# A change to a kernel

A Trainium2 kernel in raw Bass. Each change is traced through the code before it is run; then its result is given, and at the end why.

## The inputs

From the reference program:

~~~python
kernel_name = 'mk_gnn_resnorm_d1_gnn_r32_455fe7'
~~~

The reference program's inputs, by name, type and shape:

~~~text
x: float32 [3125, 128]
src: int32 [53125]
dst: int32 [53125]
L0_gnn_W1: float32 [128, 256]
L0_gnn_as1: float32 [4, 64]
L0_gnn_ad1: float32 [4, 64]
L0_gnn_b1: float32 [256]
L0_gnn_s1W: float32 [128, 256]
L0_gnn_s1b: float32 [256]
L0_gnn_W2: float32 [256, 256]
L0_gnn_as2: float32 [4, 64]
L0_gnn_ad2: float32 [4, 64]
L0_gnn_b2: float32 [256]
L0_gnn_s2W: float32 [256, 256]
L0_gnn_s2b: float32 [256]
L0_gnn_W3: float32 [256, 768]
L0_gnn_as3: float32 [6, 128]
L0_gnn_ad3: float32 [6, 128]
L0_gnn_b3: float32 [128]
L0_gnn_s3W: float32 [256, 128]
L0_gnn_s3b: float32 [128]
~~~

## The kernel

This version passes the check below. Parts that the changes do not touch are left out, as marked.

~~~python
from contextlib import ExitStack
import numpy as np
import concourse.bass as bass
from concourse import mybir
F32 = mybir.dt.float32
I32 = mybir.dt.int32
ALU = mybir.AluOpType
ACT = mybir.ActivationFunctionType
AX = mybir.AxisListType
P = 128
N = 3125
NB = -(-N // P)
NP = NB * P
E = 53125
TILES = 416
TG = 104
NG4 = TILES // TG
W = 32
GT = P // W
BN = W - 1
CUTS = 544
CG = 68
NG8 = CUTS // CG
BIG = 1.0e30
SLOPE = 0.2
EPS = 1e-5
D_OUT = 128
# ... lines 28 to 45 left out
def three_layers(tiles):
    layers = []
    for number, (D, H, C, CT) in enumerate(((128, 4, 64, 16), (256, 4, 64, 16), (256, 6, 128, 8))):
        layers.append(Layer(number, D, H, C, CT, tiles, list(layers)))
    return layers
LAYERS = three_layers(TILES)
LAYERS_CUT = three_layers(CUTS)
def wide(ap, axis, shape):
    return ap.unsqueeze(axis).broadcast_to(shape)
def build(nc, x, src, dst, params, out):
    ctx = ExitStack()
    with ctx:
        sems = {}
        def sem(name):
            if name not in sems:
                sems[name] = ctx.enter_context(nc.semaphore(name))
            return sems[name]
        def sb(name, shape, dt=F32):
            return ctx.enter_context(nc.sbuf_tensor(name, shape, dt))
        table = [nc.dram_tensor(f"table{l.number}", (NP, l.ROW), F32, kind="Internal").ap() for l in LAYERS]
        dtable = [nc.dram_tensor(f"dtable{l.number}", (NP, l.H), F32, kind="Internal").ap() for l in LAYERS]
        masks_d = nc.dram_tensor("masks_d", (CUTS, 257), F32, kind="Internal").ap()
        rows_d = nc.dram_tensor("rows_d", (TILES, 2 * P), F32, kind="Internal").ap()
        joins_d = nc.dram_tensor("joins_d", (2, CUTS), F32, kind="Internal").ap()
        acc = sb("acc", [P, 12 * NP])
# ... lines 71 to 78 left out
        iota = sb("iota", [P, W])
        spare = sb("spare", [1, 34], I32)
        ones = sb("ones", [1, P])
        vw = sb("vw", [P, 5 * 12])
        arena = sb("arena", [P, 4768])
        used = [0]
        def carve(shape, dt=F32):
            size = int(np.prod(shape[1:]))
            a = arena[0:shape[0], used[0]:used[0] + size]
            used[0] += size
            assert used[0] <= 4768, used[0]
            if len(shape) == 3:
                a = a.rearrange("p (a b) -> p a b", b=shape[2])
            return a
# ... lines 93 to 136 left out
        ps = [ctx.enter_context(nc.psum_tensor(f"ps{i}", [P, 512], F32)) for i in range(8)]
        def g_rows(l):
            t = acc[:, 8 * NP:8 * NP + 2 * l.CT * l.ROW] if l.number == 1 else ring[:, 0:2 * l.CT * l.ROW]
            return t.rearrange("p (s c) -> p s c", c=l.ROW)
        def sums(l):
            return acc[:, 0:l.Q * NP].rearrange("p (q n) -> p q n", n=NP)
# ... lines 143 to 146 left out
        def prep(k, width=512, dt=F32):
            a = ring[0:TG, k * 512:k * 512 + NG4 * (width // 4)]
            if dt is I32:
                a = a.bitcast(I32)
            return a.rearrange("p (g e) -> p g e", g=NG4)
        srcR, dstR = prep(0, dt=I32), prep(1, dt=I32)
        srcF, dstF, lastR = prep(2), prep(3), prep(4)
        mt = prep(5, width=4 * 257)
        rows4 = acc[0:1, 8 * NP:8 * NP + 4 * TILES].rearrange("p (k t) -> p k t", t=TILES)
        dstE = ring[:, 3600:3600 + TILES]
        iotaI = ring[:, 4032:4032 + W].bitcast(I32)
        tail = 12 * NP - 5632
        wofs, aofs, o = [], [], tail
        for l in LAYERS:
            wofs.append(o)
            o += l.ND * l.HC
        for l in LAYERS:
            aofs.append(o)
            o += 2 * l.HC
        prod = acc[:, o:o + 768]
        assert o + 768 <= 12 * NP
        def vvec(l):
            o = (0, 12, 36)[l.number]
            return vw[:, o:o + l.ND * 2 * l.H].rearrange("p (d h) -> p d h", h=2 * l.H)
        used[0] = 8 * NP
        def cut_carve(shape, dt=F32):
            size = int(np.prod(shape[1:]))
            a = acc[0:shape[0], used[0]:used[0] + size]
            used[0] += size
            assert used[0] <= 12 * NP, used[0]
            if dt is I32:
                a = a.bitcast(I32)
            if len(shape) == 3:
                a = a.rearrange("p (a b) -> p a b", b=shape[2])
            return a
        cutR = cut_carve([CG, NG8, 2 * P])
        cutS, cutD = cutR[:, :, 0:P], cutR[:, :, P:2 * P]
        cutN = cut_carve([CG, NG8, P])
        cutL = cut_carve([CG, NG8, P])
        cutX = cut_carve([CG, NG8, P])
        cutM = cut_carve([CG, NG8, 257])
        cutE = cut_carve([P, CUTS])
        cut4 = cut_carve([1, 4, CUTS])
        cutB = cut_carve([P, TILES])
        cutT = cut_carve([P, TILES])
        bound = cut_carve([P, 1])
        boundI = cut_carve([P, 1], I32)
        listI = cut_carve([P, TILES], I32)
        numI = cut_carve([CG, NG8], I32)
        num = cut_carve([CG, NG8])
        fromT = cut_carve([CG, NG8])
        fromI = cut_carve([CG, NG8], I32)
        low = cut_carve([CG, NG8])
        high = cut_carve([CG, NG8])
        firstF = cut_carve([1, TILES])
        squares = cut_carve([P, P])
        block = ctx.enter_context(nc.Block())
        CREDIT = {"turned": 8, "turned_used": 8, "turned_copied": 8, "expo_ready": 2, "summed": 32,
                  "window": 8, "merged": 8, "row_out0": 16, "row_out1": 16, "scores_out": 2,
                  "block_done": 2, "heads_done": 2, "skip_done": 2, "row_scored": 2, "x_copied": 2, "rows0": 16, "rows1": 16}
        def after(name, count):
            return CREDIT.get(name, 0) + count
        def give(eng, *names):
            for name in names:
                eng.sem_inc(sem(name), CREDIT[name])
        def give_dma(eng, at, *names):
            for k, name in enumerate(names):
                eng.dma_start(spare[0:1, at + 8 * k:at + 8 * k + 8],
                              src[0:8].unsqueeze(0)).then_inc(sem(name), CREDIT[name])
        def hold(eng, name):
            eng.sem_inc(sem("held_" + name), 1)
        def chunks(eng, l, chunk):
            half = l.CHUNKS // 2
            chunk(0, 0, 0, True)
            chunk(1, 0, 1, True)
            with eng.Fori(1, half - 1) as i:
                chunk(2 * i, i, 0, True)
                chunk(2 * i + 1, i, 1, True)
            chunk(l.CHUNKS - 2, half - 1, 0, True)
            chunk(l.CHUNKS - 1, half - 1, 1, False)
        def first_chunk(c):
            return isinstance(c, int) and c == 0
        def following(c, pair, par):
            return c + 1, pair + par, 1 - par
        def blocks(eng, block_of):
            with eng.Fori(0, NB // 2) as i:
                block_of(2 * i, i, 0)
                block_of(2 * i + 1, i, 1)
            block_of(NB - 1, NB // 2, 0)
        STEP_SLOTS = {
            16: {"pe": (0, 2, 4, 5, 7, 9, 11), "dve": (0, 1, 5, 6, 8, 10, 12), "act": (1, 3, 9, 10, 12)},
            8: {"pe": (0, 1, 3, 4, 5, 6), "dve": (0, 3, 4, 5, 6, 7), "act": (1, 5, 6, 7)},
        }
        ACT_LAG, DVE_LAG = 1, 2
        def due(engine, CT, t):
            return [k for k, at in enumerate(STEP_SLOTS[CT][engine]) if at == t]
        def bases(eng, l, c, lag=0):
            _, values = nc.values_load_multi_w_load_instructions(
                baseI[0:1, bass.ds(c * l.CT + DVE_LAG - lag, l.CT)], engines=[eng.engine], min_val=0, max_val=N,
                skip_runtime_bounds_check_because="destinations are node numbers")
            return values
        PAIRS = (NB - NB // 2, NB // 2)
        DEPS = (11, 11, 17)
        def lm_of(l, par):
            return lm[:, par, 0:l.CT * 2 * l.H].rearrange("p (t k) -> p t k", k=2 * l.H)
        def pairs_before(l, c, g):
            return l.group0 // 2 + c * (l.GROUPS // 2) + g // 2
        def agg_done(eng, l):
            eng.wait_ge(sem("window"), after("window", 2 * (l.tile0 + l.tiles)))
            eng.wait_ge(sem("merged"), after("merged", 2 * (l.tile0 + l.tiles)))
        def either(eng, layers, cut):
            eng.wait_ge(sem("cut_known"), 1)
            _, (cut_needed,) = nc.values_load_multi_w_load_instructions(
                spare[0:1, 32:33], engines=[eng.engine], min_val=0, max_val=1,
                skip_runtime_bounds_check_because="the flag is 0 or 1")
            with eng.If(cut_needed > 0):
                cut(eng)
                layers(LAYERS_CUT)
            with eng.Else():
                layers(LAYERS)
        def cut_sp(sp):
            sp.wait_ge(sem("cut_masks"), 1)
            sp.dma_start(masks_d.rearrange("(g p) c -> p g c", p=CG), cutM).then_inc(sem("cut_out"), 16)
            sp.wait_ge(sem("cut_dst"), 2)
            sp.dma_start(cut4[:, 0, :], cutE[P - 1:P, :]).then_inc(sem("cut_lasts"), 16)
            sp.wait_ge(sem("cut_joins"), 1)
            sp.dma_start(joins_d.unsqueeze(0), cut4[:, 2:4, :]).then_inc(sem("cut_out"), 16)
            sp.wait_ge(sem("cut_out"), 32)
            sp.wait_ge(sem("cut_ready"), 1)
        def cut_pool(pool):
            pool.iota(boundI, pattern=[[0, 1]], base=BN, channel_multiplier=BN).then_inc(sem("cut_iota"), 1)
            pool.iota(listI, pattern=[[1, TILES]], base=0, channel_multiplier=0).then_inc(sem("cut_iota"), 1)
            pool.iota(numI, pattern=[[CG, NG8]], base=0, channel_multiplier=1).then_inc(sem("cut_iota"), 1)
            pool.wait_ge(sem("cut_from"), 1)
            hold(pool, "pool")
            for g in range(NG8):
                pool.indirect_dma_start(out=cutR[:, g, :], out_offset=None, in_=rows_d,
                                        in_offset=bass.IndirectOffsetOnAxis(ap=fromI[:, g:g + 1], axis=0)
                                        ).then_inc(sem("cut_rows"), 16)
            pool.wait_ge(sem("cut_ready"), 1)
        def cut_act(act):
            act.wait_ge(sem("cut_ready"), 1)
        def cut_pe(pe):
            pe.wait_ge(sem("cut_first"), 1)
            nc.tensor.matmul(ps[0][:, 0:TILES], lhsT=ones[0:1, :], rhs=firstF, start=True, stop=True).then_inc(sem("cut_spread"), 1)
            pe.wait_ge(sem("cut_begun"), 1)
            nc.tensor.matmul(ps[1][:, 0:TILES], lhsT=squares, rhs=cutB, start=True, stop=True).then_inc(sem("cut_counted"), 1)
            half = CG * (NG8 - 1)
            for k, (name, rows) in enumerate((("cut_edges", cutD), ("cut_edges", cutS), ("cut_last", cutL))):
                pe.wait_ge(sem(name), 1)
                for g in range(NG8):
                    at = ps[2 + k][:, g * CG:(g + 1) * CG] if g < NG8 - 1 else ps[5 + k][:, 0:CG]
                    nc.tensor.transpose(at, rows[:, g, :], ident[0:CG, 0:CG]).then_inc(sem("cut_turned"), 1)
            pe.wait_ge(sem("cut_dst"), 2)
            nc.tensor.matmul(ps[0][:, 0:half], lhsT=ones[0:1, :], rhs=cutE[0:1, 0:half], start=True, stop=True).then_inc(sem("cut_firsts"), 1)
            nc.tensor.matmul(ps[1][:, 0:CG], lhsT=ones[0:1, :], rhs=cutE[0:1, half:CUTS], start=True, stop=True).then_inc(sem("cut_firsts"), 1)
            pe.wait_ge(sem("cut_ready"), 1)
        def cut_v(v):
            step = [0]
            def link(ins):
                step[0] += 1
                ins.then_inc(sem("cut_step"), 1)
                v.wait_ge(sem("cut_step"), step[0])
            v.tensor_copy(firstF, baseI[:, DVE_LAG:DVE_LAG + TILES]).then_inc(sem("cut_first"), 1)
            v.wait_ge(sem("cut_iota"), 3)
            link(v.memset(squares, 1.0))
            link(v.tensor_copy(bound, boundI))
            link(v.tensor_copy(num, numI))
            link(v.tensor_copy(cutT, listI))
            v.wait_ge(sem("cut_spread"), 1)
            v.tensor_scalar(cutB, ps[0][:, 0:TILES], bound, None, ALU.is_ge).then_inc(sem("cut_begun"), 1)
            v.wait_ge(sem("cut_counted"), 1)
            link(v.tensor_tensor(cutT, cutT, ps[1][:, 0:TILES], ALU.add))
            for g in range(NG8):
                link(v.tensor_scalar(cutB[0:CG, :], cutT[0:CG, :], num[:, g:g + 1], None, ALU.is_le))
                link(v.tensor_reduce(fromT[:, g:g + 1], cutB[0:CG, :], axis=AX.X, op=ALU.add))
            link(v.tensor_scalar(fromT, fromT, -1.0, None, ALU.add))
            v.tensor_copy(fromI, fromT).then_inc(sem("cut_from"), 1)
            link(v.tensor_tensor(high, num, fromT, ALU.subtract))
            link(v.tensor_scalar(low, high, float(BN), -1.0, ALU.mult, ALU.add))
            link(v.tensor_scalar(high, low, float(BN), None, ALU.add))
            link(v.tensor_scalar(low, low, float(N), None, ALU.min))
            lows, highs = wide(low, 2, [CG, NG8, P]), wide(high, 2, [CG, NG8, P])
            v.wait_ge(sem("cut_rows"), 16 * NG8)
            link(v.tensor_tensor(cutN, cutD, lows, ALU.is_le))
            link(v.tensor_tensor(cutX, cutD, highs, ALU.is_gt))
            link(v.tensor_tensor(cutN, cutN, cutX, ALU.add))
            link(v.tensor_tensor(cutD, cutD, lows, ALU.max))
            link(v.tensor_tensor(cutD, cutD, highs, ALU.min))
            link(v.tensor_tensor(cutX, cutD, cutS, ALU.subtract))
            link(v.tensor_tensor(cutX, cutX, cutN, ALU.mult))
            v.tensor_tensor(cutS, cutS, cutX, ALU.add).then_inc(sem("cut_edges"), 1)
            link(v.memset(cutL[:, :, P - 1:P], 1.0))
            link(v.tensor_tensor(cutL[:, :, 0:P - 1], cutD[:, :, 0:P - 1], cutD[:, :, 1:P], ALU.not_equal))
            link(v.memset(cutM[:, :, 0:1], -BIG))
            link(v.memset(cutM[:, :, P:P + 1], -BIG))
            link(v.tensor_scalar(cutM[:, :, 1:P], cutL[:, :, 0:P - 1], -BIG, None, ALU.mult))
            link(v.tensor_tensor(cutM[:, :, P + 1:2 * P + 1], cutD, cutD[:, :, 0:1].broadcast_to([CG, NG8, P]), ALU.not_equal))
            v.tensor_scalar(cutM[:, :, P + 1:2 * P + 1], cutM[:, :, P + 1:2 * P + 1], -BIG, None, ALU.mult).then_inc(sem("cut_masks"), 1)
            v.scalar_tensor_tensor(out=cutL, in0=cutN, scalar=2.0, in1=cutL, op0=ALU.mult, op1=ALU.add).then_inc(sem("cut_last"), 1)
            v.wait_ge(sem("cut_turned"), 3 * NG8)
            half = CG * (NG8 - 1)
            v.tensor_copy(cutE[:, 0:half], ps[2][:, 0:half]).then_inc(sem("cut_dst"), 1)
            v.tensor_copy(cutE[:, half:CUTS], ps[5][:, 0:CG]).then_inc(sem("cut_dst"), 1)
            link(v.tensor_copy(idx[:, 0:half], ps[3][:, 0:half]))
            link(v.tensor_copy(idx[:, half:CUTS], ps[6][:, 0:CG]))
            link(v.tensor_copy(lastE[:, 0:half], ps[4][:, 0:half]))
            link(v.tensor_copy(lastE[:, half:CUTS], ps[7][:, 0:CG]))
            v.wait_ge(sem("cut_firsts"), 2)
            link(v.tensor_tensor(dloc[:, 0:half], cutE[:, 0:half], ps[0][:, 0:half], ALU.subtract))
            link(v.tensor_tensor(dloc[:, half:CUTS], cutE[:, half:CUTS], ps[1][:, 0:CG], ALU.subtract))
            link(v.tensor_copy(baseI[:, DVE_LAG:DVE_LAG + CUTS], cutE[0:1, :]))
            v.wait_ge(sem("cut_lasts"), 16)
            link(v.memset(cut4[:, 2, 0:1], 1.0))
            link(v.tensor_tensor(cut4[:, 2, 1:CUTS], cutE[0:1, 1:CUTS], cut4[:, 0, 0:CUTS - 1], ALU.not_equal))
            link(v.tensor_tensor(cut4[:, 1, :], cutE[0:1, :], cut4[:, 0, :], ALU.not_equal))
            link(v.tensor_tensor(cut4[:, 3, :], cut4[:, 1, :], cut4[:, 2, :], ALU.add))
            v.tensor_scalar(cut4[:, 2:4, :], cut4[:, 2:4, :], -BIG, None, ALU.mult).then_inc(sem("cut_joins"), 1)
            v.wait_ge(sem("cut_joins"), 1)
            v.sem_inc(sem("cut_ready"), 1)
        @block.sync
        def _(sp):
            give_dma(sp, 0, "row_out0", "row_out1")
            sp.wait_ge(sem("pad_set"), 2)
            for rows, arr in ((srcR, src), (dstR, dst)):
                whole = 3 * TG * P
                left = E - whole
                sp.dma_start(rows[:, 0:3, :], arr[0:whole].rearrange("(g p e) -> p g e", g=3, p=TG)).then_inc(sem("edges_in"), 16)
                sp.dma_start(rows[0:left // P, 3, :], arr[whole:whole + left // P * P].rearrange("(p e) -> p e", e=P)).then_inc(sem("edges_in"), 16)
                sp.dma_start(rows[left // P:left // P + 1, 3, 0:left % P],
                             arr[whole + left // P * P:E].rearrange("(p e) -> p e", p=1)).then_inc(sem("edges_in"), 16)
            for l, o, a in zip(LAYERS, wofs, aofs):
                p = params[l.number]
                sp.dma_start(acc[:, o:o + l.ND * l.HC].rearrange("p (d c) -> p d c", c=l.HC),
                             p["W"].rearrange("(d p) c -> p d c", p=P)).then_inc(sem("weights_in"), 16)
                for k, name in enumerate(("as", "ad")):
                    row = p[name].rearrange("h c -> (h c)").unsqueeze(0).broadcast_to([P, l.HC])
                    sp.dma_start(acc[:, a + k * l.HC:a + (k + 1) * l.HC], row).then_inc(sem("weights_in"), 16)
            sp.wait_ge(sem("src_float"), 1)
            sp.wait_ge(sem("dst_float"), 1)
            for k, rows in enumerate((srcF, dstF)):
                sp.dma_start(rows_d[:, k * P:(k + 1) * P].rearrange("(g p) e -> p g e", p=TG), rows).then_inc(sem("edges_out"), 16)
            sp.wait_ge(sem("masks_made"), 3)
            sp.dma_start(masks_d[0:TILES, :].rearrange("(g p) c -> p g c", p=TG), mt).then_inc(sem("masks_out"), 16)
            sp.wait_ge(sem("joins_made"), 1)
            sp.dma_start(joins_d[:, 0:TILES].unsqueeze(0), rows4[:, 2:4, :]).then_inc(sem("masks_out"), 16)
            def load_tile_scores(l, c, pair, par):
                first = bases(sp, l, c)
                g1 = l.group0 + c * l.GROUPS
                n1 = l.chunk0 + c + 1
                sp.wait_ge(sem("turned_used"), after("turned_used", g1 - l.GROUPS))
# ... lines 398 to 410 left out
            def load_block(l, k, pair, par):
                eb = NB * l.number + k
                sp.wait_ge(sem("block_done"), after("block_done", eb + 1 - 2))
                hold(sp, "sp")
                sp.dma_start(xin[:, par, 0:l.ROW], table[l.number][bass.ds(k * P, P), :]).then_inc(sem(f"block_in{par}"), 16)
                sp.dma_start(bin_[:, par, 0:l.H], dtable[l.number][bass.ds(k * P, P), :]).then_inc(sem(f"block_in{par}"), 16)
                sp.dma_start(x0[:, par, :], table[0][bass.ds(k * P, P), 0:P]).then_inc(sem(f"block_in{par}"), 16)
            def store_rows(s, k, pair, par):
                l = LAYERS[s]
                sp.wait_ge(sem("scores_out"), after("scores_out", 2 * (NB * s + k + 1)))
                hold(sp, "sp")
                sp.dma_start(table[s][bass.ds(k * P, P), :], xo[:, par, 0:l.ROW]).then_inc(sem(f"row_out{par}"), 16)
                sp.dma_start(dtable[s][bass.ds(k * P, P), :], bo[:, par, 0:l.H]).then_inc(sem(f"row_out{par}"), 16)
            def store_out(k, par, rows):
                sp.wait_ge(sem("block_done"), after("block_done", NB * 2 + k + 1))
                hold(sp, "sp")
                sp.dma_start(out[bass.ds(k * P, rows), :], xo[0:rows, par, 0:P]).then_inc(sem(f"out{par}"), 16)
            def load_input(k, pair, par, rows=P):
                sp.wait_ge(sem(f"row_out{par}"), after(f"row_out{par}", 32 * pair))
                hold(sp, "sp")
                sp.dma_start(xo[0:rows, par, 0:P], x[bass.ds(k * P, rows), :]).then_inc(sem(f"input{par}"), 16)
# ... lines 432 to 452 left out
                    def chunk(c, pair, par, more):
                        if more:
                            load_tile_scores(l, *following(c, pair, par))
# ... lines 456 to 459 left out
                                 p["W"].rearrange("(d p) c -> p d c", p=P)).then_inc(sem("wts_in"), 16)
# ... lines 461 to 485 left out
        def _(pool):
# ... lines 487 to 498 left out
            def layers(plan):
                for l in plan:
# ... lines 501 to 505 left out
                    def gather(c, pair, par, more):
                        n = l.chunk0 + c
                        T = l.tile0 + c * l.CT
# ... lines 509 to 512 left out
                        for t in range(l.CT):
                            pool.wait_ge(sem("summed"), after("summed", T - 2 * l.CT + t + 1))
                            hold(pool, "pool")
                            pool.indirect_dma_start(
                                out=rows[:, par * l.CT + t, :], out_offset=None, in_=table[s],
                                in_offset=bass.IndirectOffsetOnAxis(ap=islot[:, par, t:t + 1], axis=0)
                            ).then_inc(sem(f"rows{par}"), 16)
# ... lines 520 to 522 left out
                    def copy_block(k, pair, par):
                        eb = NB * s + k
                        pool.wait_ge(sem("heads_done"), after("heads_done", eb))
                        hold(pool, "pool")
                        pool.tensor_copy(ab[:, 0:l.Q // 2 * P].rearrange("p (q n) -> p q n", n=P),
                                         sums(l)[:, 0:l.Q // 2, bass.ds(k * P, P)]).then_inc(sem("half_copied"), 1)
# ... lines 529 to 531 left out
        def _(act):
            give(act, "turned_copied", "window", "x_copied")
            def rows_turned(s, k, pair, par):
                l = LAYERS[s]
                tb = NB * s + k
                act.wait_ge(sem("row_turned"), tb + 1)
                act.wait_ge(sem("row_scored"), after("row_scored", tb))
                nc.scalar.activation(xoT[:, 0:l.D], ps[5][:, 0:l.D], ACT.Copy).then_inc(sem("row_copied"), 1)
            blocks(act, lambda k, pair, par: rows_turned(0, k, pair, par))
            def layers(plan):
                for l in plan:
                    s = l.number
                    HT = l.HT
# ... lines 545 to 568 left out
                    def window(T, t, at):
                        z = ps[t % 4]
                        act.wait_ge(sem("summed"), after("summed", T + 1))
                        act.wait_ge(sem("window"), after("window", 2 * T))
                        hold(act, "act")
                        nc.scalar.activation(sums(l)[:, :, bass.ds(at + 1, W - 1)],
                                             z[:, 0:l.QW].rearrange("p (q w) -> p q w", w=W)[:, :, 1:W],
                                             ACT.Copy).then_inc(sem("window"), 1)
                        nc.scalar.activation(dm[0:2 * l.H, bass.ds(at + 1, W - 1)], z[0:2 * l.H, 417:417 + W - 1],
                                             ACT.Copy).then_inc(sem("window"), 1)
                    def chunk(c, pair, par, more):
                        first = bases(act, l, c, ACT_LAG)
                        for t in range(l.CT):
                            if not (first_chunk(c) and t < ACT_LAG):
                                window(l.tile0 + c * l.CT + t - ACT_LAG, (t - ACT_LAG) % l.CT, first[t])
                            if more:
                                for k in due("act", l.CT, t):
                                    score_step(k, *following(c, pair, par))
                        if not more:
                            last = bases(act, l, l.CHUNKS - 1)
                            window(l.tile0 + l.tiles - 1, l.CT - 1, last[-1])
# ... lines 590 to 615 left out
        def _(pe):
# ... lines 617 to 625 left out
            nc.tensor.matmul(ps[6][0:1, 0:TILES], lhsT=ident[:, P - 1:P], rhs=dstE, start=True, stop=True).then_inc(sem("firsts"), 1)
            pe.wait_ge(sem("vectors"), 10)
            def row_scores(s, k, pair, par):
                l = LAYERS[s]
# ... lines 630 to 644 left out
            def layers(plan):
                for l in plan:
                    s, H, CT, HT = l.number, l.H, l.CT, l.HT
                    rows = g_rows(l)
                    def turn(c, g):
                        gg = l.group0 + c * l.GROUPS + g
                        pe.wait_ge(sem("turned_copied"), after("turned_copied", pairs_before(l, c, g)))
                        for k in range(2):
                            pe.wait_ge(sem("onehot_a"), gg + k + 1)
                            nc.tensor.transpose(ps[4][:, k * P:k * P + P], one_a[:, k, :], ident[:, :]).then_inc(sem("turned"), 1)
                    def expand(c, pair, par, g):
                        gg = l.group0 + c * l.GROUPS + g
                        if g % 2 == 0:
                            pe.wait_ge(sem("turned_copied"), after("turned_copied", pairs_before(l, c, g) + 1))
                        if g == 0:
                            pe.wait_ge(sem(f"bwin{par}"), l.slot0 + 16 * CT * (pair + 1))
                        nc.tensor.matmul(ps[5][:, g * GT * H:(g + 1) * GT * H], lhsT=one_t[:, g % 2, :],
                                         rhs=bblk[:, par, g * GT * H:(g + 1) * GT * H], start=True, stop=True).then_inc(sem("turned_used"), 1)
# ... lines 663 to 670 left out
                            if step < half:
                                turn(c, 2 * step)
                        elif step == half + 1:
                            pe.wait_ge(sem("scored"), n + 1)
                            hold(pe, "pe")
                            nc.tensor.transpose(ps[6][0:HT, 0:P], scl[:, 0:HT], ident[:, :]).then_inc(sem("score_turned"), 1)
                        elif step == half + 2:
                            pe.wait_ge(sem("segmax"), n + 1)
                            hold(pe, "pe")
                            nc.tensor.transpose(ps[7][0:1, 0:HT], mseg[0:HT, 0:1], ident[0:HT, 0:HT]).then_inc(sem("ends"), 1)
                            nc.tensor.transpose(ps[7][0:1, 128:128 + HT], mseg[0:HT, P - 1:P], ident[0:HT, 0:HT]).then_inc(sem("ends"), 1)
                        elif step == half + 3:
                            pe.wait_ge(sem("running"), n + 1)
                            nc.tensor.matmul(ps[7][0:HT, 256:257], lhsT=rrow[:, 0:HT], rhs=ones[0:1, 0:1], start=True, stop=True).then_inc(sem("spread"), 1)
                            pe.wait_ge(sem("factor"), n + 1)
                            nc.tensor.matmul(ps[7][:, 384:384 + HT], lhsT=ones[0:1, :], rhs=frow[:, 0:HT], start=True, stop=True).then_inc(sem("spread"), 1)
                        else:
                            pe.wait_ge(sem("wT"), n + 1)
                            hold(pe, "pe")
                            nc.tensor.transpose(ps[7][:, 0:HT], mrun[0:HT, :], ident[0:HT, 0:HT]).then_inc(sem("weights_turned"), 1)
                            nc.tensor.transpose(ps[6][:, 128:128 + HT], wT[0:HT, :], ident[0:HT, 0:HT]).then_inc(sem("weights_turned"), 1)
                    for k in range(steps):
                        score_step(k, 0, 0, 0)
                    def chunk(c, pair, par, more):
                        for t in range(CT):
                            T = l.tile0 + c * CT + t
                            g = t // GT
                            z = ps[t % 4]
                            pe.wait_ge(sem("weighted"), T + 1)
                            if t == 0:
                                pe.wait_ge(sem("weights"), 2 * (l.chunk0 + c + 1))
                                pe.wait_ge(sem("last_max"), l.chunk0 + c + 1)
                            pe.wait_ge(sem("window"), after("window", 2 * (T - 3)))
                            pe.wait_ge(sem("merged"), after("merged", 2 * (T - 3)))
                            w = sw[:, g % 2, t % GT * H * W:(t % GT + 1) * H * W]
                            for d in range(l.ND):
                                nc.tensor.matmul(z[:, d * H * W:(d + 1) * H * W], lhsT=rows[:, par * CT + t, d * P:(d + 1) * P],
                                                 rhs=w, start=True, stop=True)
                            nc.tensor.matmul(z[0:2 * H, 416:416 + W], lhsT=lm[:, par, t * 2 * H:(t + 1) * 2 * H],
                                             rhs=one_b[:, g % 2, t % GT * W:(t % GT + 1) * W], start=True, stop=True).then_inc(sem("summed"), 1)
                            if more:
                                for k in due("pe", CT, t):
                                    score_step(k, *following(c, pair, par))
                    chunks(pe, l, chunk)
                    agg_done(pe, l)
                    pe.wait_ge(sem("wts_in"), 64 * (s + 1))
                    Wv = wts[:, 0:l.ND * l.HC].rearrange("p (d c) -> p d c", c=l.HC)
                    sWv = wts[:, l.ND * l.HC:l.ND * (l.HC + l.OUT)].rearrange("p (d c) -> p d c", c=l.OUT)
                    def finish_block(k, pair, par):
                        eb = NB * s + k
                        pe.wait_ge(sem(f"block_in{par}"), 48 * (PAIRS[par] * s + pair + 1))
                        pe.wait_ge(sem("x_copied"), after("x_copied", eb))
                        for d in range(l.ND):
                            last = nc.tensor.transpose(ps[4][:, d * P:(d + 1) * P], xin[:, par, d * P:(d + 1) * P], ident[:, :])
                        last.then_inc(sem("x_turned"), 1)
                        pe.wait_ge(sem("dm_copied"), eb + 1)
                        hold(pe, "pe")
                        nc.tensor.transpose(ps[6][:, 0:2 * H], dmb[0:2 * H, :], ident[0:2 * H, 0:2 * H]).then_inc(sem("dm_turned"), 1)
                        pe.wait_ge(sem("half_copied"), 2 * (eb + 1))
                        pe.wait_ge(sem("block_done"), after("block_done", eb))
                        for h in range(H):
                            at = h * l.C
                            for d in range(l.ND):
                                last = nc.tensor.matmul(ps[at // 512][:, at % 512:at % 512 + l.C], lhsT=ab[:, (d * H + h) * P:(d * H + h + 1) * P],
                                                        rhs=Wv[:, d, at:at + l.C], start=d == 0, stop=d == l.ND - 1)
                        last.then_inc(sem("heads_done"), 1)
                        pe.wait_ge(sem("x_copied"), after("x_copied", eb + 1))
                        for at in range(0, l.HC, 512):
                            n = min(512, l.HC - at)
                            for d in range(l.ND):
                                nc.tensor.matmul(ps[2 + at // 512][:, 0:n], lhsT=xT[:, d * P:(d + 1) * P], rhs=Wv[:, d, at:at + n],
                                                 start=d == 0, stop=d == l.ND - 1)
                        for d in range(l.ND):
                            last = nc.tensor.matmul(ps[1][:, 256:256 + l.OUT], lhsT=xT[:, d * P:(d + 1) * P], rhs=sWv[:, d, :],
                                                    start=d == 0, stop=d == l.ND - 1)
                        last.then_inc(sem("skip_done"), 1)
                        if s < 2:
                            row_scores(s + 1, k, pair, par)
                    blocks(pe, finish_block)
            either(pe, layers, cut_pe)
        @block.vector
        def _(v):
            step = [0]
            def link(ins):
                step[0] += 1
                ins.then_inc(sem("prep_step"), 1)
                v.wait_ge(sem("prep_step"), step[0])
            give(v, "expo_ready", "merged", "scores_out", "block_done")
            v.memset(srcR[:, 3, :], 0).then_inc(sem("pad_set"), 1)
            v.memset(dstR[:, 3, :], N).then_inc(sem("pad_set"), 1)
            v.memset(ones[:, :], 1.0).then_inc(sem("ones"), 1)
            v.memset(vrow[:, :], 0.0)
            v.memset(arow[:, :], -BIG)
            link(v.memset(urow[:, :], 0.0))
            v.wait_ge(sem("edges_in"), 96)
            v.tensor_copy(dstF, dstR).then_inc(sem("dst_float"), 1)
            v.tensor_copy(srcF, srcR).then_inc(sem("src_float"), 1)
            v.wait_ge(sem("dst_float"), 1)
            link(v.memset(lastR[:, :, P - 1:P], 1.0))
            v.tensor_tensor(lastR[:, :, 0:P - 1], dstF[:, :, 0:P - 1], dstF[:, :, 1:P], ALU.not_equal).then_inc(sem("last_made"), 1)
            v.memset(mt[:, :, 0:1], -BIG).then_inc(sem("masks_made"), 1)
            v.memset(mt[:, :, P:P + 1], -BIG).then_inc(sem("masks_made"), 1)
            link(v.tensor_tensor(mt[:, :, P + 1:2 * P + 1], dstF, dstF[:, :, 0:1].broadcast_to([TG, NG4, P]), ALU.not_equal))
            link(v.tensor_scalar(mt[:, :, P + 1:2 * P + 1], mt[:, :, P + 1:2 * P + 1], -BIG, None, ALU.mult))
            v.wait_ge(sem("last_made"), 1)
            v.tensor_scalar(mt[:, :, 1:P], lastR[:, :, 0:P - 1], -BIG, None, ALU.mult).then_inc(sem("masks_made"), 1)
            v.wait_ge(sem("iota"), 1)
            link(v.tensor_copy(iota[:, :], iotaI))
            v.wait_ge(sem("edges_turned"), 12)
            v.tensor_copy(dstE, ps[0][:, 0:TILES]).then_inc(sem("dstE"), 1)
            v.tensor_copy(idx[:, 0:TILES], ps[1][:, 0:TILES]).then_inc(sem("idx_made"), 1)
            link(v.tensor_copy(lastE[:, 0:TILES], ps[2][:, 0:TILES]))
            v.wait_ge(sem("dstE"), 1)
            link(v.memset(baseI[:, 0:DVE_LAG], 0))
            v.tensor_copy(baseI[:, DVE_LAG:DVE_LAG + TILES], dstE[0:1, :]).then_inc(sem("bases_made"), 1)
            v.wait_ge(sem("firsts"), 2)
            link(v.tensor_tensor(dloc[:, 0:TILES], dstE, ps[3][:, 0:TILES], ALU.subtract))
            link(v.tensor_copy(rows4[:, 0, :], ps[6][0:1, 0:TILES]))
            link(v.tensor_tensor(rows4[:, 2, :], rows4[:, 0, :], dstE[0:1, :], ALU.subtract))
            link(v.tensor_reduce(rows4[:, 3, 0:1], rows4[:, 2, :], axis=AX.X, op=ALU.max))
            v.tensor_scalar(spare[0:1, 32:33], rows4[:, 3, 0:1], float(W), None, ALU.is_ge).then_inc(sem("cut_known"), 1)
            v.wait_ge(sem("cut_known"), 1)
            link(v.memset(rows4[:, 2, 0:1], 1.0))
            link(v.tensor_tensor(rows4[:, 2, 1:TILES], dstE[0:1, 1:TILES], rows4[:, 0, 0:TILES - 1], ALU.not_equal))
            link(v.tensor_tensor(rows4[:, 1, :], dstE[0:1, :], rows4[:, 0, :], ALU.not_equal))
            link(v.tensor_tensor(rows4[:, 3, :], rows4[:, 1, :], rows4[:, 2, :], ALU.add))
            v.tensor_scalar(rows4[:, 2:4, :], rows4[:, 2:4, :], -BIG, None, ALU.mult).then_inc(sem("joins_made"), 1)
            v.wait_ge(sem("weights_in"), 144)
            for l, o, a in zip(LAYERS, wofs, aofs):
                for k in range(2):
                    for d in range(l.ND):
                        v.tensor_tensor(prod[:, 0:l.HC], acc[:, o + d * l.HC:o + (d + 1) * l.HC],
                                        acc[:, a + k * l.HC:a + (k + 1) * l.HC], ALU.mult).then_inc(sem("vproduct"), 1)
                        v.wait_ge(sem("vproduct"), (0, 2, 6)[l.number] + k * l.ND + d + 1)
                        v.tensor_reduce(vvec(l)[:, d, k * l.H:(k + 1) * l.H], prod[:, 0:l.HC].rearrange("p (h c) -> p h c", c=l.C),
                                        axis=AX.X, op=ALU.add).then_inc(sem("vectors"), 1)
                        v.wait_ge(sem("vectors"), (0, 2, 6)[l.number] + k * l.ND + d + 1)
            v.memset(acc[:, 4 * NP:8 * NP], 0.0).then_inc(sem("sums_zero"), 1)
            def scores_out(s, k, pair, par):
                l = LAYERS[s]
                tb = NB * s + k
                v.wait_ge(sem("row_scored"), after("row_scored", tb + 1))
                if s == 0:
                    v.wait_ge(sem(f"row_out{par}"), after(f"row_out{par}", 32 * pair))
                v.tensor_copy(xo[:, par, l.D:l.ROW], ps[7][:, 0:l.H]).then_inc(sem("scores_out"), 1)
                v.tensor_copy(bo[:, par, 0:l.H], ps[7][:, l.H:2 * l.H]).then_inc(sem("scores_out"), 1)
            with v.Fori(0, NB // 2) as i:
                scores_out(0, 2 * i, i, 0)
                scores_out(0, 2 * i + 1, i, 1)
            v.wait_ge(sem("row_out0"), after("row_out0", 32 * (NB // 2)))
            v.memset(xo[:, 0, 0:P], 0.0).then_inc(sem("last_rows_zero"), 1)
            scores_out(0, NB - 1, NB // 2, 0)
            def layers(plan):
                for l in plan:
                    s, H, CT, HT, C1 = l.number, l.H, l.CT, l.HT, l.CT + 1
                    rows = g_rows(l)
                    half = l.GROUPS // 2
                    steps = half + 5
                    by_head = lambda a: a.rearrange("p (h t) -> p h t", h=H)
                    with_carry = lambda a: a[:, 0:H * C1].rearrange("p (h t) -> p h t", h=H)
                    for par in range(2):
                        v.wait_ge(sem(f"row_out{par}"), after(f"row_out{par}", 32 * PAIRS[par] * (s + 1)))
                    v.memset(arow[:, :], -BIG).then_inc(sem("carry_clear"), 1)
                    v.memset(bblk[:, :, :], 0.0).then_inc(sem("layer_clear"), 1)
                    v.wait_ge(sem("layer_clear"), s + 1)
                    v.wait_ge(sem("bases_made"), 1)
                    def onehot(c, g, buf, name):
                        v.tensor_tensor(buf[:, g % 2, :].rearrange("p (t w) -> p t w", w=W),
                                        wide(iota[:, :], 1, [P, GT, W]),
                                        wide(dloc[:, bass.ds(c * CT + g * GT, GT)], 2, [P, GT, W]),
                                        ALU.is_equal).then_inc(sem(name), 1)
                    def score_step(step, c, pair, par):
                        n = l.chunk0 + c
                        if step < half:
                            for g in (2 * step, 2 * step + 1):
                                gg = l.group0 + c * l.GROUPS + g
                                if g % 2 == 0:
                                    v.wait_ge(sem("turned"), after("turned", gg))
                                onehot(c, g, one_a, "onehot_a")
                        elif step == half:
                            v.wait_ge(sem("turned_used"), after("turned_used", l.group0 + (c + 1) * l.GROUPS))
                            v.wait_ge(sem(f"rows{par}"), after(f"rows{par}", l.slot0 + 16 * CT * (pair + 1)))
                            v.tensor_tensor(by_head(sc[:, 0:HT]), rows[:, par * CT:(par + 1) * CT, l.D:l.ROW].rearrange("p t h -> p h t"),
                                            ps[5][:, 0:HT].rearrange("p (t h) -> p h t", h=H), ALU.add).then_inc(sem("score_sum"), 1)
                            v.wait_ge(sem("score_sum"), n + 1)
                            v.scalar_tensor_tensor(out=scl[:, 0:HT], in0=sc[:, 0:HT], scalar=SLOPE, in1=sc[:, 0:HT],
                                                   op0=ALU.mult, op1=ALU.max).then_inc(sem("scored"), 1)
                        elif step == half + 1:
                            v.wait_ge(sem("score_turned"), n + 1)
                            v.wait_ge(sem(f"mask{par}"), l.mask0 + 16 * l.MASKS * (pair + 1))
                            v.tensor_tensor_scan(fsc[0:HT, :], mask[0:HT, par, 0:P], ps[6][0:HT, 0:P], 0.0,
                                                 ALU.add, ALU.max).then_inc(sem("forward"), 1)
                            v.wait_ge(sem("forward"), n + 1)
                            v.tensor_tensor_scan(mseg[0:HT, ::-1], mask[0:HT, par, P:0:-1], fsc[0:HT, ::-1], 0.0,
                                                 ALU.add, ALU.max).then_inc(sem("segmax"), 1)
                        elif step == half + 2:
                            v.tensor_copy(with_carry(qrow)[:, :, 0:1], with_carry(urow)[:, :, CT:C1]).then_inc(sem("chain_in"), 1)
                            v.tensor_copy(with_carry(arow)[:, :, 1:C1], wide(joins[:, par, CT:2 * CT], 1, [1, H, CT])).then_inc(sem("chain_in"), 1)
                            v.wait_ge(sem("ends"), 2 * (n + 1))
                            v.tensor_copy(with_carry(qrow)[:, :, 1:C1], by_head(ps[7][0:1, 128:128 + HT])).then_inc(sem("chain_in"), 1)
                            v.wait_ge(sem("chain_in"), 3 * (n + 1))
                            v.tensor_tensor_scan(urow[:, 0:H * C1], arow[:, 0:H * C1], qrow[:, 0:H * C1], 0.0,
                                                 ALU.add, ALU.max).then_inc(sem("chain"), 1)
                            v.wait_ge(sem("chain"), n + 1)
                            v.tensor_tensor(by_head(vrow[:, 0:HT]), with_carry(urow)[:, :, 0:CT], wide(joins[:, par, 0:CT], 1, [1, H, CT]),
                                            ALU.add).then_inc(sem("incoming"), 1)
                            v.wait_ge(sem("incoming"), n + 1)
                            v.tensor_tensor(rrow[:, 0:HT], vrow[:, 0:HT], ps[7][0:1, 0:HT], ALU.max).then_inc(sem("running"), 1)
                            v.wait_ge(sem("running"), n + 1)
                            v.tensor_tensor(xrow[:, 0:HT], vrow[:, 0:HT], rrow[:, 0:HT], ALU.subtract).then_inc(sem("chain_gap"), 1)
                        elif step == half + 3:
                            v.wait_ge(sem("spread"), 2 * (n + 1))
                            v.scalar_tensor_tensor(out=mrun[0:HT, :], in0=mask[0:HT, par, P + 1:2 * P + 1], scalar=ps[7][0:HT, 256:257],
                                                   in1=mseg[0:HT, :], op0=ALU.add, op1=ALU.max).then_inc(sem("run_max"), 1)
                            v.tensor_copy(fac[:, par, 0:HT], ps[7][:, 384:384 + HT]).then_inc(sem("factors"), 1)
                            v.wait_ge(sem("run_max"), n + 1)
                            v.tensor_tensor(expo[0:HT, :], ps[6][0:HT, 0:P], mrun[0:HT, :], ALU.subtract).then_inc(sem("expo_ready"), 1)
                            v.wait_ge(sem("factors"), n + 1)
                            v.tensor_tensor(by_head(fdg[0:2 * H, 0:HT]), by_head(fac[0:2 * H, par, 0:HT]),
                                            wide(ident[0:2 * H, 0:H], 2, [2 * H, H, CT]), ALU.mult).then_inc(sem("own_factor"), 1)
                            v.wait_ge(sem("own_factor"), n + 1)
                            v.tensor_reduce(facT[0:2 * H, par, 0:CT], fdg[0:2 * H, 0:HT].rearrange("p (h t) -> p t h", h=H),
                                            axis=AX.X, op=ALU.add).then_inc(sem("head_factor"), 1)
                        else:
                            v.wait_ge(sem("weights_turned"), 2 * (n + 1))
                            if l.tiles == TILES:
                                lasts = lastE[:, bass.ds(c * CT, CT)]
                            else:
                                code = lastE[:, bass.ds(c * CT, CT)]
                                v.wait_ge(sem("last_max"), n)
                                v.tensor_scalar(counted[:, 0:CT], code, 2.0, None, ALU.is_lt).then_inc(sem("counted"), 1)
                                v.wait_ge(sem("counted"), 5 * n + 1)
                                v.scalar_tensor_tensor(out=seg_last[:, 0:CT], in0=counted[:, 0:CT], scalar=2.0, in1=code,
                                                       op0=ALU.mult, op1=ALU.add).then_inc(sem("counted"), 1)
                                v.wait_ge(sem("counted"), 5 * n + 2)
                                v.tensor_scalar(seg_last[:, 0:CT], seg_last[:, 0:CT], -2.0, None, ALU.add).then_inc(sem("counted"), 1)
                                v.wait_ge(sem("weights"), 2 * (n + 1))
                                v.tensor_tensor(by_head(wE[:, par, 0:HT]), by_head(wE[:, par, 0:HT]),
                                                wide(counted[:, 0:CT], 1, [P, H, CT]), ALU.mult).then_inc(sem("counted"), 1)
                                v.tensor_tensor(lm_of(l, par)[:, :, 0:H], lm_of(l, par)[:, :, 0:H],
                                                wide(counted[:, 0:CT], 2, [P, CT, H]), ALU.mult).then_inc(sem("counted"), 1)
# ... lines 912 to 972 left out
                    def finish_block(k, pair, par):
                        eb = NB * s + k
                        did = [0]
                        def dep(ins):
                            did[0] += 1
                            ins.then_inc(sem(f"finish{s}"), 1)
                            v.wait_ge(sem(f"finish{s}"), DEPS[s] * k + did[0])
# ... lines 980 to 992 left out
                        dep(v.tensor_tensor(den, den, e2[:, H:2 * H], ALU.add))
                        dep(v.tensor_scalar(den, den, 1e-16, None, ALU.add))
                        dep(v.reciprocal(rden, den))
                        dep(v.tensor_tensor(r2.rearrange("p (k h) -> p k h", h=H), e2.rearrange("p (k h) -> p k h", h=H),
# ... lines 997 to 1016 left out
                        v.wait_ge(sem("preact"), eb + 1)
                        v.tensor_scalar(tmin[:, 0:l.OUT], tsum[:, 0:l.OUT], 0.0, None, ALU.min).then_inc(sem("negative"), 1)
                        v.wait_ge(sem("elu"), 2 * (eb + 1))
                        if s < 2:
# ... lines 1021 to 1026 left out
                        else:
# ... lines 1028 to 1032 left out
                            dep(v.bn_aggr(scal[:, 46:48], scal[:, 40:46]))
                            v.tensor_scalar(scal[:, 49:50], scal[:, 47:48], EPS, None, ALU.add).then_inc(sem("variance"), 1)
                            v.wait_ge(sem("deviation"), k + 1)
                            dep(v.reciprocal(scal[:, 51:52], scal[:, 50:51]))
                            if par == 0:
                                v.wait_ge(sem("out0"), 16 * pair) if not isinstance(pair, int) or pair else None
                            v.tensor_scalar(xo[:, par, 0:P], t1[:, 0:P], scal[:, 46:47], scal[:, 51:52], ALU.subtract, ALU.mult)\
                                .then_inc(sem("block_done"), 1)
# ... lines 1041 to 1043 left out
def kernel(**inputs):
# ... lines 1045 to 1048 left out
    def put(name):
        a = np.ascontiguousarray(inputs[name])
        arrays["in_" + name] = a
        return nc.dram_tensor("in_" + name, a.shape, mybir.dt.from_np(a.dtype), kind="ExternalInput").ap()
# ... lines 1053 to 1057 left out
    out = nc.dram_tensor("out_0", (N, D_OUT), F32, kind="ExternalOutput").ap()
# ... lines 1059 to 1062 left out
~~~

## The check

Each version is built for the chip and then run in the instruction-level simulator with its race detector on. The run must end, and the outputs must be finite and agree with the reference within bounds. A version can fail by a data race, a semaphore race, a deadlock, NaN or inf, wrong values, a read of memory that it has not written, or a refusal by the build. The simulator fills memory that was never written with NaN and refuses most reads of bytes that still belong to an earlier tile.

## Change 1, to the kernel above

~~~diff
--- before.py
+++ after.py
@@ -788,7 +788,7 @@
             link(v.tensor_copy(rows4[:, 0, :], ps[6][0:1, 0:TILES]))
             link(v.tensor_tensor(rows4[:, 2, :], rows4[:, 0, :], dstE[0:1, :], ALU.subtract))
             link(v.tensor_reduce(rows4[:, 3, 0:1], rows4[:, 2, :], axis=AX.X, op=ALU.max))
-            v.tensor_scalar(spare[0:1, 32:33], rows4[:, 3, 0:1], float(W), None, ALU.is_ge).then_inc(sem("cut_known"), 1)
+            v.tensor_scalar(spare[0:1, 32:33], rows4[:, 3, 0:1], -1.0, None, ALU.is_ge).then_inc(sem("cut_known"), 1)
             v.wait_ge(sem("cut_known"), 1)
             link(v.memset(rows4[:, 2, 0:1], 1.0))
             link(v.tensor_tensor(rows4[:, 2, 1:TILES], dstE[0:1, 1:TILES], rows4[:, 0, 0:TILES - 1], ALU.not_equal))
~~~

### Trace

1. There is one hunk, in the vector preamble. The `tensor_scalar` that writes the flag `spare[0:1, 32:33]` from `rows4[:, 3, 0:1]` now compares with -1.0 instead of `float(W)` = 32. Shapes, engine, buffers and the increment of `cut_known` stay.

2. What value does the flag take? `rows4[:, 2, :]` is the last destination of each tile minus `dstE[0:1, :]`, the first. The maximum over 416 tiles goes to `rows4[:, 3, 0:1]`, and `link` waits for it. Ordered destinations give differences of at least 0, so `is_ge -1.0` yields 1. The flag is within `max_val=1`; the initial DMAs into `spare` touch only words 0 to 31. Every engine passing through `either` now runs `cut` and `layers(LAYERS_CUT)`. An average of 17 edges per node makes a tile span about 8 nodes, so this path may previously have been skipped.

3. Are the cuts computed correctly? `bound[p]` is 31 + 31p. The ones matmul counts bounds not above each tile's first node, so `cutT[t]` = t + floor(first/31). `fromT` counts starts not above the cut number, minus 1. Cut 0 gives tile 0, window 0. A middle cut gives window j = num - fromT, low = 31j-1 and high = 31j+30. The last tile ends its real work near 415+100 = 515, below 544. Later cuts have low held to 3125 by `ALU.min`, and all their edges are marked in `cutN`.

4. Can a base be negative or too high? Window 0 has low = -1, but no destination is below 0, so its clamp leaves 0. The largest base is 3125, which satisfies `max_val=N`; the window write reaches 3125+31 = 3156, inside NP = 3200. Sources of marked edges become the clamped destination, so the gather index also stays at most 3125.

5. Do clamped edges corrupt sums? They are coded 2 in `cutL`; the later branch makes `counted` with `is_lt 2.0` and multiplies `wE` and `lm_of` by it. They may raise a running maximum, which rescales the softmax without adding weight. The rest of `weight` and `merge` is left out.

6. Does the vector chain in `cut_v` have gaps? `squares`, `bound`, `num` and `cutT` are linked. `cutB` is waited for through PE's `cut_counted`. The final write of `cutS` has no link, but PE waits for `cut_edges`. `cutE` is read by PE and SP after `cut_dst` 2, and by Vector after `cut_firsts` 2. `cutM` and `joins_d` go out on `cut_out`, waited for only at 32, which meets the Trainium skill's DMA rule that only the full increment means data landed.

7. Do the PSUM banks collide? `ps[0]` and `ps[1]` are rewritten only after `cut_dst`, behind Vector's earlier reads. The 24 transposes use banks 2 to 7 and Vector waits for `3 * NG8` = 24. Widths are 476 and 68 fp32, within one 2 KiB bank as the skill's PSUM page requires. GpSimd touches no PSUM here.

8. Does the space fit? `cut_carve` starts at 25600 and takes about 11750 words per partition, below the 12800 left. No allocation grows. It overlaps `rows4` and the temporary weights, however.

9. Could Pool's `iota` into `listI` land on attention vectors still being read? `listI` sits near 36330, inside the vectors of layer 2 (36096 to 37632). `cut_known` precedes Vector's `weights_in` loop, so that wait alone does not order it. Pool's preamble is partly left out, as is where it calls `either`; whether it waits for the vectors or table rows first cannot be read. The same applies to `cutR` over `rows4`, whose DMA posts `masks_out`. No printed line proves a race, because the deciding waits are unseen.

10. Can the run hang? `cut_iota` receives 3, `cut_rows` 128, `cut_turned` 24, `cut_firsts` 2 and `cut_lasts` 16, each equal to its wait. All five engines have a cut routine; four wait for `cut_ready`, which Vector raises after `cut_joins`. With 34 chunks at CT 16 and 68 at CT 8, the chunk pairs are even. No cycle appears.

11. The change forces an otherwise complete route with valid indices and matched counts. The riskiest access is Pool's early `iota` in step 9, whose closing line is not printed; the data hazards inside the cut itself close with `link`, `cut_dst` and `cut_ready`. The forecast is a pass, with a possible data race as the main residual risk.

Verdict before the run: it passes the check (chance of passing: 71 in 100).

### Result

The version failed with a data race.

~~~text
RaceCondition: Single-core race (core 0)
WRITE(acc) without proper synchronization with prior op WRITE(acc) that updates weights_in to 128, but this WRITE only waited on weights_in >= 0. The prior op is SDMA packets on HWDGE queue of SP (qSPDynamicHW) engines 0,1,2,3,4,5,6,7,8,9,10,11,12,13,14,15 (#15 on engine 0).
Prior Instruction I-68 :  SP DMACopy out=[dt.float32@acc_set+36096:[[38400, 128], [1, 768]]] in=[dt.float32@in_L0_gnn_as3_set:[[0, 128], [1, 768]]] queue=qSPDynamicHW mode=Copy oob_is_err=True cce_op=AluOpType.bypass single_packet=False ant_dge_precooked=True  update:S[weights_in]+=16
Current Instruction I-4965 :  PL Iota out=[dt.int32@acc_set+36329:[[38400, 128], [1, 1]]] pattern=[[0, 1]] base=31 channel_multiplier=31  update:S[cut_iota]++1
~~~

## Trying a fix

Step 9 found the place: Pool's `boundI` iota, at word 36329, lies in the 768 words from 36096 that SP's `in_L0_gnn_as3` DMA fills. The message's `weights_in` 128 against 0 is its missing wait. A repair needs the end of Vector's reads too, so `vectors` 10 fits; `masks_out` and `edges_out` share the slip.

~~~diff
--- before.py
+++ after.py
@@ -266,4 +266,5 @@
                 layers(LAYERS)
         def cut_sp(sp):
+            sp.wait_ge(sem("masks_out"), 32)
             sp.wait_ge(sem("cut_masks"), 1)
             sp.dma_start(masks_d.rearrange("(g p) c -> p g c", p=CG), cutM).then_inc(sem("cut_out"), 16)
@@ -275,4 +276,7 @@
             sp.wait_ge(sem("cut_ready"), 1)
         def cut_pool(pool):
+            pool.wait_ge(sem("vectors"), 10)
+            pool.wait_ge(sem("edges_out"), 32)
+            pool.wait_ge(sem("masks_out"), 32)
             pool.iota(boundI, pattern=[[0, 1]], base=BN, channel_multiplier=BN).then_inc(sem("cut_iota"), 1)
             pool.iota(listI, pattern=[[1, TILES]], base=0, channel_multiplier=0).then_inc(sem("cut_iota"), 1)
~~~

`vectors` reaches 10 only after `weights_in` 144 and the last attention read, so all three iotas follow both. Two DMAs each bring `edges_out` and `masks_out` to 32, which guards the `rows_d` gather, `rows4` under `cutR`, and the rewrites of `masks_d` and `joins_d`. None of these increments depends on the cut, so no cycle is expected. The main risk is a second fault in the previously skipped layer branch, part of which is left out. Chance of passing: 72 in 100.

The patched version passed the check.

The run confirms that the reported race is gone with the cut still forced; it was not run on a chip. `vectors` 10 cures the fault. The cause's "`masks_out` and `edges_out` share the slip" is a guess at left-out lines: existing waits there may already cover both, and no run tested those three added waits alone. They may be more order than needed.

## Why change 1 failed

The rule, from the code and the message: a write into reused memory must be ordered after both its last writer and its last readers, here by one wait or by several. `cut_known` opens the branch but is posted before `v.wait_ge(sem("weights_in"), 144)`, so it serves for neither. Before the change the passing kernel likely took the `Else` branch, where these iotas do not run.

A chip could be harmed: the Trainium skill says engines meet only through semaphores. The DMA could overwrite `boundI`, or Vector could multiply by iota bits; not run.

The trace in hindsight. Step 9 found the hazard, then left it undecided: "No printed line proves a race, because the deciding waits are unseen." Step 11 kept it as a residual risk and forecast a pass, which needed some unseen wait to exist. The printed lines leaned the other way: `cut_pool` begins with iotas and no wait, and `either` adds `cut_known` alone. `pe.wait_ge(sem("vectors"), 10)` in PE's code shows which semaphore Pool's path needed.

Step 9 also named `listI` and passed over `boundI` just before it, which Pool writes first. Step 5's "coded 2" is incomplete: a marked edge whose `cutL` was already 1 gets 3, which `is_lt 2.0` removes as well.

The second doubt in step 9, `cutR` over `rows4` and its outgoing DMA, stays undecided: the patched version adds `masks_out` 32 there, and its pass does not show whether that wait was missing. The arithmetic in steps 3, 4, 7 and 10 holds.

To carry over. When a change makes a formerly skipped branch run, list each first write into reused memory on every engine and find what orders it after both the old writer and the old readers; the semaphore that opens the branch may be posted too early to serve.
